# A change to a kernel

A Trainium2 kernel in raw Bass. Each change is traced through the code before it is run; then its result is given, and at the end why.

## The inputs

From the reference program:

~~~python
kernel_name = 'mk_gnn_resnorm_d1_gnn_r64_184bc8'
_drawn_inputs = setup_inputs
def setup_inputs(seed: int=0):
    np.random.seed(seed)
    _w = jnp.asarray
    def _rec_inputs():
        import jax
        import jax.numpy as jnp
        _gk = jax.random.key(seed)
        x = -0.0003713 + 1 * jax.random.normal(jax.random.fold_in(_gk, 1), (50000, 256), jnp.float32)
        src = jax.random.randint(jax.random.fold_in(_gk, 2), (25000,), 0, 50000, jnp.int32)
        dst = jnp.minimum((50000 * jax.random.uniform(jax.random.fold_in(_gk, 3), (25000,)) ** 2.0).astype(jnp.int32), 49999)
        _o = jnp.argsort(dst, stable=True)
        src = src[_o]
        dst = dst[_o]
        return (x, src, dst)
    x, src, dst = _rec_inputs()
    def _L0_gnn_setup():
        import jax, jax.numpy as jnp
        import numpy as np
        N = 50000
        E = 500000
        D = 256
        key = jax.random.key(seed)
        ks = jax.random.split(key, 12)
        s = 0.02
        x = jax.random.normal(ks[0], (N, D), dtype=jnp.float32)
        edge_index = jax.random.randint(ks[1], (2, E), 0, N, dtype=jnp.int64)
        W1 = jax.random.normal(ks[2], (D, 2 * D), dtype=jnp.float32) * s
        b1 = jax.random.normal(ks[3], (D,), dtype=jnp.float32) * s
        W2 = jax.random.normal(ks[4], (D, D), dtype=jnp.float32) * s
        b2 = jax.random.normal(ks[5], (D,), dtype=jnp.float32) * s
        w_ih = jax.random.normal(ks[6], (3 * D, D), dtype=jnp.float32) * s
        w_hh = jax.random.normal(ks[7], (3 * D, D), dtype=jnp.float32) * s
        b_ih = jax.random.normal(ks[8], (3 * D,), dtype=jnp.float32) * s
        b_hh = jax.random.normal(ks[9], (3 * D,), dtype=jnp.float32) * s
        gamma = jnp.ones((D,), dtype=jnp.float32)
        beta = jnp.zeros((D,), dtype=jnp.float32)
        return {'x': x, 'edge_index': edge_index, 'W1': W1, 'b1': b1, 'W2': W2, 'b2': b2, 'w_ih': w_ih, 'w_hh': w_hh, 'b_ih': b_ih, 'b_hh': b_hh, 'gamma': gamma, 'beta': beta}
    _L0_gnn_all = _L0_gnn_setup()
    _L0_gnn_in = {k: v for k, v in _L0_gnn_all.items() if k in ('W1', 'b1', 'W2', 'b2', 'w_ih', 'w_hh', 'b_ih', 'b_hh', 'gamma', 'beta')}
    del _L0_gnn_all
    return {'x': x, 'src': src, 'dst': dst, 'L0_gnn_W1': _L0_gnn_in['W1'], 'L0_gnn_b1': _L0_gnn_in['b1'], 'L0_gnn_W2': _L0_gnn_in['W2'], 'L0_gnn_b2': _L0_gnn_in['b2'], 'L0_gnn_w_ih': _L0_gnn_in['w_ih'], 'L0_gnn_w_hh': _L0_gnn_in['w_hh'], 'L0_gnn_b_ih': _L0_gnn_in['b_ih'], 'L0_gnn_b_hh': _L0_gnn_in['b_hh'], 'L0_gnn_gamma': _L0_gnn_in['gamma'], 'L0_gnn_beta': _L0_gnn_in['beta']}
def setup_inputs(seed=0):
    import zlib
    import numpy as np
    out = dict(_drawn_inputs(seed))
    spreads = {'L0_gnn_gamma': (1.0, 0.2), 'L0_gnn_beta': (0.0, 0.1)}
    factors = {'L0_gnn_W1': 7.12,
     'L0_gnn_b1': 8.0,
     'L0_gnn_W2': 6.92,
     'L0_gnn_b2': 8.0,
     'L0_gnn_w_ih': 6.696,
     'L0_gnn_b_ih': 5.35,
     'L0_gnn_b_hh': 8.0}
    for name, (base, spread) in spreads.items():
        noise = np.random.default_rng([zlib.crc32(name.encode()), seed]).standard_normal(out[name].shape)
        drawn = base * np.exp(spread * noise) if base else spread * noise
        out[name] = jnp.asarray(drawn.astype(out[name].dtype))
    for name, factor in factors.items():
        out[name] = (out[name] * factor).astype(out[name].dtype)
    return out
~~~

## The kernel

This version passes the check below. Parts that the changes do not touch are left out, as marked.

~~~python
from contextlib import ExitStack
import numpy as np
import concourse.bass as bass
from concourse import mybir
P = 128
D = 256
KC = D // P
G3 = 3 * D
NODES = 50000
EDGES = 25000
BLOCKS = 392
PAIRS = BLOCKS // 2
NODES_PAD = BLOCKS * P
TILES = 196
EDGES_PAD = TILES * P
QUAD = 4
SPAN = QUAD * P
LAG = 2 * QUAD
QU = 4
TURNS = PAIRS // QU
XE = 4
EU = 4
LOC = G3
HALF = G3 + 4
ROW = 2 * HALF
SLOTS = P - 2
# ... lines 27 to 29 left out
T_LOW = 8
CODE_EXP = 127 + 10 - 24
EPS_LN = 1e-5
EPS_CNT = 1e-8
C_IDENT, C_LOWER, C_UPTO, C_IOTA = 0, P, 2 * P, 3 * P
# ... lines 35 to 52 left out
def gnn_layer(nc, x, xt, src, dst, w1t, b1, w2, b2, wiht, whht, bih, bhh, gamma, beta, consts, out):
    f32, f32r, i32 = mybir.dt.float32, mybir.dt.float32r, mybir.dt.int32
# ... lines 55 to 57 left out
    with ctx:
        def sb(name, shape, dt=f32, until=ctx):
            return until.enter_context(nc.sbuf_tensor(name, shape, dt))
        def sem(name):
            return ctx.enter_context(nc.semaphore(name))
# ... lines 63 to 66 left out
        counts = nc.dram_tensor("counts", [2, BLOCKS * P], f32, kind="Internal").ap()
        cst = sb("cst", [P, C_ALL])
        ident = cst[:, C_IDENT:C_IDENT + P]
# ... lines 70 to 73 left out
        srci, dsti = sb("srci", [P, TILES], i32), sb("dsti", [P, TILES], i32)
        blkf, locf, ranks = (sb(n, [P, TILES]) for n in ("blkf", "locf", "ranks"))
        slot_row = sb("slot_row", [P, BLOCKS], i32)
        slot_used = sb("slot_used", [P, BLOCKS])
        rcount = sb("rcount", [P, BLOCKS])
        whh = sb("whh", [P, KC, G3])
        bias_hn = sb("bias_hn", [P, D], f32r)
# ... lines 81 to 86 stand in the diff
        levels = sb("levels", [1, 1], i32)
        early = ExitStack()
        before, put = sb("before", [P, ROW], f32r, until=early), sb("put", [P, ROW], f32r, until=early)
        total = sb("total", [P, 2, G3], until=early)
        bias_c, bias_gate = sb("bias_c", [P, G3], until=early), sb("bias_gate", [P, G3], until=early)
        edges_of, at_least_1 = sb("edges_of", [P, BLOCKS], until=early), sb("at_least_1", [P, BLOCKS], until=early)
        count_rows = sb("count_rows", [P, 4, 2, P], until=early)
# ... lines 94 to 104 stand in the diff
        rank = sb("rank", [P, 2], until=early)
        picked = sb("picked", [P, BLOCKS], fp16, until=early)
        setup = ExitStack()
        stage = sb("stage", [P, 2 * KC, D], until=setup)
# ... lines 109 to 129 stand in the diff
        uu, yy = sb("uu", [P, QU, 2 * D]), sb("yy", [P, QU, 2 * D])
        pn = [ctx.enter_context(nc.psum_tensor(f"banks{i}", [P, 2, 2, 512], f32)) for i in range(2)]
        pe_t, p_cum = pn[0][:, 0, 0, :], pn[0][:, 0, 1, :]
        p_tab, p_cnt = pn[0][:, 1, 0, :], pn[0][:, 1, 1, :]
        p_hid, p_g = pn[1][:, 0, :, :], pn[1][:, 1, :, :]
        ld_e, ld_c, ld_w1, ld_w = sem("ld_e"), sem("ld_c"), sem("ld_w1"), sem("ld_w")
        idx_ready, w1_hi, w1_ready = sem("idx_ready"), sem("w1_hi"), sem("w1_ready")
        b2_ready, wc_mm, wc_hi, wc_lo = sem("b2_ready"), sem("wc_mm"), sem("wc_hi"), sem("wc_lo")
        rb_mm, rb_cp, rb_step, rb_ready = sem("rb_mm"), sem("rb_cp"), sem("rb_step"), sem("rb_ready")
        cn_ready, cn_mm, cn_cp, cn_put = sem("cn_ready"), sem("cn_mm"), sem("cn_cp"), sem("cn_put")
        idx_now = sem("idx_now")
        got_src, got_dst, e_stored = sems("got_src", XE), sems("got_dst", XE), sems("e_stored", EU)
        e_xt, e_hi, e_lo = sem("e_xt"), sem("e_hi"), sem("e_lo")
        e_hid, e_sil, e_sh, e_sl = sems("e_hid", KC), sems("e_sil", KC), sems("e_sh", KC), sems("e_sl", KC)
        e_g, e_gh, e_gl, e_loc = sems("e_g", 2), sems("e_gh", 2), sems("e_gl", 2), sem("e_loc")
        e_oh, e_cum, e_rank, e_one, e_tab = (sem(n) for n in ("e_oh", "e_cum", "e_rank", "e_one", "e_tab"))
        pool_passed, dve_passed, sp_passed = sem("pool_passed"), sem("dve_passed"), sem("sp_passed")
        t_step, tab_ready, rc_step, rc_ready = sem("t_step"), sem("tab_ready"), sem("rc_step"), sem("rc_ready")
        node_const, mg_zero = sem("node_const"), sem("mg_zero")
        lv_top, lv_row, lv_ready = sem("lv_top"), sem("lv_row"), sem("lv_ready")
        v_init, v_cn = sem("v_init"), sem("v_cn")
        v_zero, v_oh, v_tab, v_step, v_rows = (sem(n) for n in ("v_zero", "v_oh", "v_tab", "v_step", "v_rows"))
# ... lines 152 to 157 left out
        S = {n: sem(n) for n in names}
        def need(eng, s, value):
            if not isinstance(value, int) or value > 0:
                eng.wait_ge(s, value)
        def need_apart(eng, passed, s, value):
            need(eng, s, value)
            eng.sem_inc(passed)
# ... lines 165 to 168 left out
        def quad(g, u):
            return g * 2 + u // QUAD
        def has_tile(g, u):
            return not isinstance(g, int) or 0 <= slot(g, u) < TILES
        def has_quad(g, u):
# ... lines 174 to 187 stand in the diff
            return q // 2 + 1 if isinstance(q, int) else (q - u) // 2 + u // 2 + 1
        def node_turns(eng, parts, first, last):
            def step(q, u):
                for part, lag in parts:
                    if not isinstance(q, int) or 0 <= q + lag < PAIRS:
                        part(q + lag, (u + lag) % QU)
            head = QU * (-(min(lag for _, lag in parts) // QU) + 1)
            tail = PAIRS - QU * -(-max(lag for _, lag in parts) // QU)
            for q in range(first, head):
                step(q, q % QU)
            with eng.Fori(head // QU, tail // QU) as g:
                for u in range(QU):
                    step(g * QU + u, u)
            for q in range(tail, PAIRS + last):
                step(q, q % QU)
        block = ctx.enter_context(nc.Block())
        W_LOADS = 12
# ... lines 205 to 210 stand in the diff
            sp.dma_start(dsti[:, :], dst.rearrange("(p t) -> p t", p=P)).then_inc(ld_e, 16)
# ... lines 212 to 228 stand in the diff
            def store_messages(g, u):
                g, u = ago(g, u, LAG)
                if has_tile(g, u):
                    t = slot(g, u)
                    sp.wait_ge(e_gl[0], t + 1)
                    sp.wait_ge(e_gl[1], t + 1)
                    sp.wait_ge(e_loc, t + 1)
# ... lines 236 to 254 stand in the diff
                        sp.dma_start(sums[h][bass.ds(q * P, P), :], put[:, :].bitcast(f32)).then_inc(v_put, 16)
                        need_apart(sp, sp_passed, v_put, q * 32 + (16 * h + 16))
                sp.wait_ge(cn_put, 32 * len(CHUNKS))
                with sp.Fori(0, n_levels) as lv:
                    with sp.Fori(0, PAIRS) as q:
                        for h in range(2):
                            n = lv * BLOCKS + q * 2 + h
                            sp.dma_start(before[:, :].bitcast(f32), sums[h][bass.ds(q * P, P), :]).then_inc(v_prev, 16)
                            need_apart(sp, sp_passed, v_add, n + 1)
                            sp.dma_start(sums[h][bass.ds(q * P, P), :], put[:, :].bitcast(f32)).then_inc(v_put, 16)
# ... lines 265 to 287 left out
        def gather(dst_tile, table, rows, done, bound=None):
# ... lines 289 to 293 left out
        def _(pool):
            last_row = pool.to_reg(EDGES_PAD - 1)
            pool.wait_ge(ld_e, 32)
            def gather_edges(t0, turn_no, side):
# ... lines 298 to 300 left out
                nc.gpsimd.tensor_copy(src_now[:, side, :], srci[:, bass.ds(t0, XE)]).then_inc(idx_now, 1)
                nc.gpsimd.tensor_copy(dst_now[:, side, :], dsti[:, bass.ds(t0, XE)]).then_inc(idx_now, 1)
                pool.wait_ge(idx_now, 2 * turn_no + 2)
                for u in range(XE):
                    need_apart(pool, pool_passed, e_xt, t0 + (u - XE + 1))
                    gather(xsrc[:, u, :], src_now[:, side, u:u + 1], x, got_src[u])
                    gather(xdst[:, u, :], dst_now[:, side, u:u + 1], x, got_dst[u])
            E_TURNS = TILES // XE
            gather_edges(0, 0, 0)
            nc.gpsimd.memset(halves[:, :], -0.5).then_inc(node_const, 1)
# ... lines 311 to 320 stand in the diff
                    nc.gpsimd.tensor_copy(rows_now[:, 2 * u:2 * u + 4], slot_row[:, bass.ds(2 * q, 4)])\
                        .then_inc(idx_now, 1)
                    pool.wait_ge(idx_now, 2 * E_TURNS + duo(q, u))
                def gather_rows(q, u):
                    if u % 2 == 0 and not summed:
                        copy_rows(q, u)
                    for h in range(2):
                        to = mg[:, u, h, :].bitcast(f32)
                        need_apart(pool, pool_passed, S[f"n_sg{h}"], q - QU + 1)
                        if summed:
                            nc.gpsimd.dma_start(to, sums[h][bass.ds(q * P, P), :])\
                                .then_inc(got_m[2 * u + h], 16)
# ... lines 333 to 339 stand in the diff
                        .then_inc(S["n_xb"], 1)
                def inv_std1(q, u):
                    if u % 2 == 1:
                        pool.wait_ge(S["n_v1"], duo(q, u))
                        need(pool, S["n_u"], q - QU + 1)
# ... lines 345 to 347 left out
                            in1=halves[:, :], op=ALU.pow).then_inc(S["n_r1"], 1)
                def inv_std2(q, u):
                    pool.wait_ge(S["n_v2"], q + 1)
# ... lines 351 to 357 stand in the diff
            with pool.If(n_levels > 1):
                with pool.Fori(0, n_levels) as lv:
                    with pool.Fori(0, BLOCKS) as b:
                        n = lv * BLOCKS + b
                        pool.wait_ge(v_rows, lv + 1)
# ... lines 363 to 367 left out
                pool.wait_ge(tab_ready, 2)
# ... lines 369 to 372 left out
        def _(act):
# ... lines 374 to 392 left out
            def edge_message_hi(g, u, part):
                t = slot(g, u)
                n0, n1 = ((0, 2 * D), (2 * D, G3))[part]
# ... lines 396 to 398 left out
            def edge_slot(g, u):
# ... lines 400 to 407 left out
            for n in range(QUAD):
                edge_slot(0, n)
            for i in range(KC):
                act.wait_ge(wc_mm, i + 1)
                for c, (n0, n1) in enumerate(((0, 2 * D), (2 * D, G3))):
                    nc.scalar.activation(wsh[:, i, n0:n1], (p_hid, p_g)[i][:, c, 0:n1 - n0], ACT.Copy).then_inc(wc_hi, 1)
# ... lines 414 to 424 stand in the diff
                nc.scalar.activation(rz[:, u % 2, h, :], pn[u % 2][:, h, 0, :], ACT.Sigmoid).then_inc(S[f"n_rz{h}"], 1)
            def gates0(q, u):
                gates(q, u, 0)
# ... lines 428 to 435 left out
            def tanh(q, u):
                act.wait_ge(S["n_npre"], q + 1)
                need(act, S["n_xn"], q - 1)
                nc.scalar.activation(nt[:, u % 2, :], npre[:, u % 2, :], ACT.Tanh).then_inc(S["n_tanh"], 1)
            def last_norm(q, u):
                act.wait_ge(S["n_nmr"], q + 1)
                need(act, n_stored[u], 16 * nth(q, u))
                for h in range(2):
                    last = nc.scalar.activation(yy[:, u, h * D:(h + 1) * D], uu[:, u, h * D:(h + 1) * D],
                                                ACT.Identity, bias=nmr[:, u, h:h + 1], scale=rs2[:, u, h:h + 1])
                last.then_inc(S["n_y"], 1)
            def squares(q, u):
                act.wait_ge(S["n_nm2"], q + 1)
                need(act, S["n_v2"], q - QU + 1)
                need(act, n_stored[u], 16 * nth(q, u))
                for h in range(2):
# ... lines 452 to 461 stand in the diff
        def _(dve):
            dve.wait_ge(ld_e, 32)
            dve.wait_ge(ld_c, 16)
# ... lines 465 to 468 left out
            nc.vector.tensor_copy(blocks[:, :], cst[:, C_BLOCK:C_BLOCK + BLOCKS]).then_inc(idx_ready, 1)
            nc.vector.tensor_scalar(iota1[:, :], cst[:, C_IOTA:C_IOTA + P], 1.0, None, ALU.add).then_inc(idx_ready, 1)
            nc.vector.tensor_scalar(pairi[:, :], srci[:, :], 8, None, ALU.arith_shift_right).then_inc(idx_ready, 1)
            nc.vector.tensor_scalar(parity[:, :], srci[:, :], 1, None, ALU.bitwise_and).then_inc(idx_ready, 1)
            nc.vector.tensor_scalar(place[:, :], srci[:, :], 1, None, ALU.arith_shift_right).then_inc(idx_ready, 1)
            nc.vector.memset(ones[:, :].bitcast(f32), 1.0).then_inc(idx_ready, 1)
            nc.vector.memset(ranks[:, :], 0.0).then_inc(idx_ready, 1)
# ... lines 476 to 480 left out
            nc.vector.scalar_tensor_tensor(out=blkf[:, :], in0=pairf[:, :], scalar=2.0, in1=parityf[:, :],
                                           op0=ALU.mult, op1=ALU.add).then_inc(idx_ready, 1)
            nc.vector.tensor_scalar(locf[:, :], loci[:, :], 1.0, None, ALU.add).then_inc(idx_ready, 1)
            dve.wait_ge(idx_ready, N_IDX)
# ... lines 485 to 494 stand in the diff
                dve.wait_ge(e_hi, t + 1)
                need(dve, e_hid[1], k - 1)
                nc.vector.tensor_tensor(el[at], pe_t.rearrange("p (c e) -> p c e", c=2 * KC), eh[at].bitcast(f32),
                                        ALU.subtract).then_inc(e_lo, 1)
            def edge_block(g, u):
                t = slot(g, u)
                need(dve, e_tab, t - 1)
# ... lines 502 to 528 left out
            def edge_message_lo(g, u, part):
                t = slot(g, u)
                n0, n1 = ((0, 2 * D), (2 * D, G3))[part]
# ... lines 532 to 537 left out
            def edge_slot(g, u):
# ... lines 539 to 545 left out
                if u % 2 == 1 and has_quad(*ago(g, u, QUAD)):
# ... lines 547 to 549 left out
                    edge_local(g, u)
                    edge_message_lo(g, u, 0)
                    edge_message_lo(g, u, 1)
# ... lines 553 to 589 stand in the diff
                nc.vector.tensor_scalar(low, code, 13, T_LOW - 1, ALU.arith_shift_right, ALU.bitwise_and)\
# ... lines 591 to 628 stand in the diff
                nc.vector.memset(put[:, :].bitcast(f32), 0.0).then_inc(v_zero, 1)
                dve.wait_ge(v_zero, 1)
                nc.vector.tensor_copy(put[:, LOC:LOC + 1], cst[:, C_PART:C_PART + 1]).then_inc(v_zero, 1)
                dve.wait_ge(v_cn, 1)
                for r in range(2):
                    for c in range(len(CHUNKS)):
                        last = nc.vector.tensor_scalar(count_rows[:, c, r, :], cst[:, C_IOTA:C_IOTA + P], float(SLOTS + r),
                                                       None, ALU.is_equal)
                    last.then_inc(v_zero, 1)
                def first_sums(b, stored):
# ... lines 639 to 646 left out
                    nc.vector.tensor_copy(put[:, 0:G3], total[:, 1, :]).then_inc(v_acc, 1)
                    dve.wait_ge(v_acc, b * 3 + 3)
                    nc.vector.tensor_tensor(put[:, HALF:HALF + G3], total[:, 1, :], put[:, 0:G3].bitcast(f32),
                                            ALU.subtract).then_inc(v_init, 1)
# ... lines 651 to 653 left out
                with dve.Fori(0, n_levels) as lv:
                    with dve.Fori(0, TILES) as t:
                        dve.wait_ge(v_tab, lv * TILES + t + 1)
                        nc.vector.tensor_scalar(ohb[:, 0, :], blocks[:, :], blkf[:, bass.ds(t, 1)], None,
                                                ALU.is_equal).then_inc(v_oh, 1)
                        nc.vector.tensor_scalar(oha[:, 0, :], slots[:, :], ranks[:, bass.ds(t, 1)],
# ... lines 660 to 666 stand in the diff
                        n = lv * BLOCKS + b
                        dve.wait_ge(v_got, n * 16 + 16)
                        nc.vector.tensor_scalar(oh[:, 0, 0, :], iota1[:, :], mg[:, 0, 0, LOC:LOC + 1].bitcast(f32),
                                                slot_used[:, bass.ds(b, 1)], ALU.is_equal, ALU.mult)\
# ... lines 671 to 676 left out
                        dve.wait_ge(v_acc, n * 3 + (3 * BLOCKS + 1))
# ... lines 678 to 686 left out
            def one_hot(q, u):
                for h in range(2):
                    need(dve, S[f"n_sg{h}"], q - QU + 1)
                    dve.wait_ge(got_m[2 * u + h], 16 * (nth(q, u) + 1))
                    last = nc.vector.tensor_scalar(oh[0:SLOTS, u, h, :], iota1[0:SLOTS, :],
# ... lines 692 to 740 left out
            def var_eps2(q, u):
# ... lines 742 to 749 left out
            def stats1(q, u):
                dve.wait_ge(S["n_xn"], q + 1)
                for h in range(2):
                    last = nc.vector.bn_stats(st1[:, u, h, :], xn[:, u, h * D:(h + 1) * D])
                last.then_inc(S["n_s1"], 1)
            def aggregate1(q, u):
                need_apart(dve, dve_passed, S["n_s1"], q + 1)
                for h in range(2):
                    last = nc.vector.bn_aggr(ag1[:, u, h, :], st1[:, u, h, :])
                last.then_inc(S["n_a1"], 1)
            def var_eps1(q, u):
                if u % 2 == 1:
# ... lines 762 to 770 stand in the diff
                return nc.tensor.matmul(out_, lhsT, rhs, start=start, stop=stop, skip_group_check=skip)
            pe.wait_ge(ld_c, 16)
            pe.wait_ge(idx_ready, N_IDX)
            def edge_transpose(g, u):
                t, nth_ = slot(g, u), quad(g, u) + 1
                pe.wait_ge(got_src[u % XE], 16 * nth_)
                pe.wait_ge(got_dst[u % XE], 16 * nth_)
                need(pe, e_lo, t)
                for c in range(2 * KC):
                    tile = (xsrc if c < KC else xdst)[:, u % XE, (c % KC) * P:(c % KC + 1) * P]
                    last = nc.tensor.transpose(pe_t[:, c * P:(c + 1) * P], tile, ident)
                last.then_inc(e_xt, 1)
# ... lines 783 to 807 left out
            def edge_project(g, u):
# ... lines 809 to 812 left out
                for part, (n0, n1) in enumerate(((0, 2 * D), (2 * D, G3))):
                    need(pe, e_gl[part], t)
                    o = p_g[:, part, 0:n1 - n0]
                    for m in range(KC):
# ... lines 817 to 819 left out
                        last = mm(o, l, wsh[:, m, n0:n1], False, m == KC - 1, True)
                    last.then_inc(e_g[part], 1)
            def edge_slot(g, u):
# ... lines 823 to 832 left out
            for n in range(QUAD):
                edge_slot(0, n)
            pe.wait_ge(ld_w, 16 * W_LOADS)
            for i in range(KC):
                for c, (n0, n1) in enumerate(((0, 2 * D), (2 * D, G3))):
                    for o in range(KC):
                        last = mm((p_hid, p_g)[i][:, c, 0:n1 - n0], w2s[:, o, i * P:(i + 1) * P], wih[:, o, n0:n1],
# ... lines 840 to 873 stand in the diff
            with pe.If(n_levels > 1):
                pe.sem_inc(v_tab)
                pe.sem_inc(v_sum)
                with pe.Fori(0, n_levels) as lv:
                    def level_tile(t, first):
                        pe.wait_ge(v_oh, (lv * TILES + t) * 2 + 2)
                        mm(p_tab[:, 0:BLOCKS], oha[:, 0, :], ohb[:, 0, :], first, True, True).then_inc(v_tab, 1)
# ... lines 881 to 883 left out
                    with pe.Fori(0, BLOCKS) as b:
                        pe.wait_ge(v_one, lv * BLOCKS + b + 1)
# ... lines 886 to 910 left out
def kernel(x, src, dst, L0_gnn_W1, L0_gnn_b1, L0_gnn_W2, L0_gnn_b2, L0_gnn_w_ih, L0_gnn_w_hh,
# ... lines 912 to 931 left out
    for name, a in ins.items():
        arrays[f"in_{name}"] = a
        args.append(nc.dram_tensor(f"in_{name}", a.shape, mybir.dt.from_np(a.dtype), kind="ExternalInput").ap())
    args.append(nc.dram_tensor("out_y", (NODES_PAD, D), mybir.dt.float32, kind="ExternalOutput").ap())
# ... lines 936 to 938 left out
~~~

## The check

Each version is built for the chip and then run in the instruction-level simulator with its race detector on. The run must end, and the outputs must be finite and agree with the reference within bounds. A version can fail by a data race, a semaphore race, a deadlock, NaN or inf, wrong values, a read of memory that it has not written, or a refusal by the build. The simulator fills memory that was never written with NaN and refuses most reads of bytes that still belong to an earlier tile. The race detector takes semaphore waits and drains, with what follows from them, as order. Queue order serves between TensorE's matmuls and transposes, except in the row-tile case below; on another engine it does not order a compute instruction's write after an earlier compute instruction's read, whatever the distance. It also counts as data races, when nothing orders them, two engines on one PSUM bank and 32-partition quadrant, reads included; two matmuls from different row tiles of one tiling mode into one bank and quadrant; and two Pool instructions in which different Q7 cores both read or both write the same 16 partitions, the cores being counted from each operand's start partition. A wait on an engine's compute instruction covers its earlier compute instructions. Most reads of SBUF or PSUM bytes last written under another tensor's name are refused, padding included.

## Change 1, to the kernel above

~~~diff
--- before.py
+++ after.py
@@ -81,6 +81,7 @@
         bias_rows = sb("bias_rows", [P, ROW], f32r)
         ones = sb("ones", [P, P], f32r)
         gammab, betab = sb("gammab", [P, D]), sb("betab", [P, 2 * D])
+        warm = sb("warm", [P, 1])
         rows_now = sb("rows_now", [P, 2 * QU], i32)
         halves = sb("halves", [P, 4])
         top, levf, levi = sb("top", [P, 1]), sb("levf", [1, 1]), sb("levi", [1, 1], i32)
@@ -94,11 +95,11 @@
         slot_bits, slot_parts = sb("slot_bits", [P, 3, BLOCKS], i32, until=early), sb("slot_parts", [P, 4, BLOCKS], until=early)
         eh, el = (sb(n, [P, 2, 2 * KC, SPAN], f32r, until=early) for n in ("eh", "el"))
         sil = sb("sil", [P, KC, SPAN], until=early)
+        w1h, w1l = (sb(n, [P, 2 * KC, D], f32r, until=early) for n in ("w1h", "w1l"))
+        xsrc, xdst = (sb(n, [P, XE, D], until=early) for n in ("xsrc", "xdst"))
         silh, sill = (sb(n, [P, 2, KC, SPAN], f32r, until=early) for n in ("silh", "sill"))
-        w1h, w1l = (sb(n, [P, 2 * KC, D], f32r, until=early) for n in ("w1h", "w1l"))
         wsh, wsl = sb("wsh", [P, KC, G3], f32r, until=early), sb("wsl", [P, KC, G3], f32r, until=early)
         b1s = sb("b1s", [P, KC], until=early)
-        xsrc, xdst = (sb(n, [P, XE, D], until=early) for n in ("xsrc", "xdst"))
         src_now, dst_now = sb("src_now", [P, 2, XE], i32, until=early), sb("dst_now", [P, 2, XE], i32, until=early)
         ohb, oha = sb("ohb", [P, 2, BLOCKS], fp16, until=early), sb("oha", [P, 2, P], fp16, until=early)
         ohl = sb("ohl", [P, 2, P], fp16, until=early)
@@ -109,21 +110,19 @@
         w2s, b2s = sb("w2s", [P, KC, D], until=setup), sb("b2s", [P, KC], until=setup)
         b2b = sb("b2b", [P, KC, P], until=setup)
         wih = sb("wih", [P, KC, G3], until=setup)
-        brow = sb("brow", [1, 6 * D], until=setup)
         parity, place, pairi, loci = (sb(n, [P, TILES], i32, until=setup) for n in ("parity", "place", "pairi", "loci"))
         pairf, parityf = sb("pairf", [P, TILES], until=setup), sb("parityf", [P, TILES], until=setup)
-        b_hi, b_lo = sb("b_hi", [P, D], f32r, until=setup), sb("b_lo", [P, D], until=setup)
-        c_hi, c_lo = sb("c_hi", [P, G3], f32r, until=setup), sb("c_lo", [P, G3], until=setup)
         setup.close()
         msg = sb("msg", [P, EU, ROW], f32r, until=early)
         early.close()
         xs, xts = sb("xs", [P, QU, 2 * D]), sb("xts", [P, QU, 2 * D])
         xb, xn = sb("xb", [P, QU, 2 * D]), sb("xn", [P, QU, 2 * D])
+        nt, diff, zd = (sb(n, [P, 2, 2 * D]) for n in ("nt", "diff", "zd"))
         mg = sb("mg", [P, QU, 2, ROW], f32r)
         oh = sb("oh", [P, QU, 2, P], f32r)
         rz = sb("rz", [P, 2, 2, 2 * D])
         rhn, npre = sb("rhn", [P, 2, 2, D]), sb("npre", [P, 2, 2 * D])
-        nt, diff, zd, tg = (sb(n, [P, 2, 2 * D]) for n in ("nt", "diff", "zd", "tg"))
+        tg = sb("tg", [P, 2, 2 * D])
         st1, ag1 = sb("st1", [P, QU, 2, 6]), sb("ag1", [P, QU, 2, 2])
         usum, nm2, sq2 = (sb(n, [P, QU, 2]) for n in ("usum", "nm2", "sq2"))
         ve1, ve2, rs1, rs2, nmr = (sb(n, [P, QU, 2]) for n in ("ve1", "ve2", "rs1", "rs2", "nmr"))
@@ -174,14 +173,18 @@
             return not isinstance(g, int) or 0 <= quad(g, u) < TILES // QUAD
         EDGE_SLOTS = TILES + LAG
         EDGE_HEAD = 12
-        def edge_slots(eng, part, first=0):
+        def edge_slots(eng, part, first=0, also=None):
             for n in range(first, EDGE_HEAD):
                 part(n // 8, n % 8)
+                if also is not None:
+                    also(n)
             with eng.Fori(1, TILES // 8 - 1) as g:
                 for v in range(8):
                     part(g + (4 + v) // 8, (4 + v) % 8)
             for n in range(TILES - 8, EDGE_SLOTS):
                 part(n // 8, n % 8)
+                if also is not None:
+                    also(n)
         def nth(q, u):
             return (q if isinstance(q, int) else q - u) // QU + (0 if isinstance(q, int) else u // QU)
         def duo(q, u):
@@ -205,6 +208,10 @@
         N_IDX = 16
         RB_STEPS = 9
         CHUNKS = ((0, P), (P, 2 * P), (2 * P, 3 * P), (3 * P, BLOCKS))
+        def store_counts(eng, c):
+            b0, b1 = CHUNKS[c]
+            eng.dma_start(counts[:, b0 * P:b1 * P].rearrange("r (b l) -> b r l", l=P),
+                          count_rows[0:b1 - b0, c, :, :]).then_inc(cn_put, 16)
         @block.sync
         def _(sp):
             sp.dma_start(srci[:, :], src.rearrange("(p t) -> p t", p=P)).then_inc(ld_e, 16)
@@ -212,17 +219,16 @@
             sp.dma_start(cst[:, :], consts).then_inc(ld_c, 16)
             sp.dma_start(stage[:, :, :], w1t.rearrange("(k p) n -> p k n", p=P)).then_inc(ld_w1, 16)
             row = "(a n) -> a n"
-            more = [(wih[:, :, :], wiht.rearrange("(k p) n -> p k n", p=P)),
-                    (w2s[:, :, :], w2.rearrange("(k p) n -> p k n", p=P)),
-                    (brow[:, 0:3 * D], bih.rearrange(row, a=1)),
-                    (brow[:, 3 * D:6 * D], bhh.rearrange(row, a=1)),
+            more = [(b2s[:, k:k + 1], b2[k * P:(k + 1) * P].rearrange("(p a) -> p a", a=1)) for k in range(KC)]
+            more += [(b1s[:, k:k + 1], b1[k * P:(k + 1) * P].rearrange("(p a) -> p a", a=1)) for k in range(KC)]
+            more += [(w2s[:, :, :], w2.rearrange("(k p) n -> p k n", p=P)),
+                    (wih[:, :, :], wiht.rearrange("(k p) n -> p k n", p=P)),
                     (whh[:, :, :], whht.rearrange("(k p) n -> p k n", p=P)),
+                    (bias_gate[:, :], bih.rearrange(row, a=1).to_broadcast([P, G3])),
+                    (total[:, 0, :], bhh.rearrange(row, a=1).to_broadcast([P, G3])),
                     (gammab[:, :], gamma.rearrange(row, a=1).to_broadcast([P, D])),
                     (betab[:, 0:D], beta.rearrange(row, a=1).to_broadcast([P, D])),
                     (betab[:, D:2 * D], beta.rearrange(row, a=1).to_broadcast([P, D]))]
-            for k in range(KC):
-                more.append((b2s[:, k:k + 1], b2[k * P:(k + 1) * P].rearrange("(p a) -> p a", a=1)))
-                more.append((b1s[:, k:k + 1], b1[k * P:(k + 1) * P].rearrange("(p a) -> p a", a=1)))
             for a, b in more:
                 sp.dma_start(a, b).then_inc(ld_w, 16)
             assert len(more) == W_LOADS
@@ -236,19 +242,14 @@
                     sp.dma_start(messages[bass.ds(t * P, P), :], msg[:, u % EU, :].bitcast(f32))\
                         .then_inc(e_stored[u % EU], 16)
             edge_slots(sp, store_messages)
-            def store_counts():
-                for c, (b0, b1) in enumerate(CHUNKS):
-                    sp.dma_start(counts[:, b0 * P:b1 * P].rearrange("r (b l) -> b r l", l=P),
-                                 count_rows[0:b1 - b0, c, :, :]).then_inc(cn_put, 16)
-            sp.wait_ge(cn_cp, 2)
-            store_counts()
             sp.wait_ge(lv_ready, 1)
             n_levels = sp.value_load(levels[0:1, 0:1], min_val=1, max_val=MAX_LEVELS)
             with sp.If(n_levels > 1):
                 sp.wait_ge(cn_put, 16 * len(CHUNKS))
                 sp.sem_inc(v_cn)
                 sp.wait_ge(v_zero, 4)
-                store_counts()
+                for c in range(len(CHUNKS)):
+                    store_counts(sp, c)
                 with sp.Fori(0, PAIRS) as q:
                     for h in range(2):
                         sp.wait_ge(v_init, q * 2 + (h + 1))
@@ -311,10 +312,17 @@
             with pool.Fori(0, E_TURNS // 2) as g:
                 for side in range(2):
                     gather_edges((g * 2 + (side + 1)) * XE, g * 2 + (side + 1), (side + 1) % 2)
+            pool.wait_ge(rb_ready, 2)
+            for m in range(KC):
+                pool.wait_ge(e_hid[m], TILES // QUAD)
+                pool.wait_ge(e_sl[m], TILES // QUAD)
+            for u in range(QU // 2, QU):
+                for h in range(2):
+                    nc.gpsimd.tensor_copy(mg[:, u, h, :], bias_rows[:, :].bitcast(f32)).then_inc(mg_zero, 1)
+            pool.wait_ge(tab_ready, 1)
+            pool.wait_ge(mg_zero, 2 * QU)
             for u in range(EU):
                 pool.wait_ge(e_stored[u], 16 * (TILES // EU))
-            pool.wait_ge(tab_ready, 1)
-            pool.wait_ge(mg_zero, 2 * QU)
             def node_stage(summed):
                 def copy_rows(q, u):
                     need(pool, S["n_oh"], q - QU + 2)
@@ -333,7 +341,7 @@
                         else:
                             gather(to, rows_now[:, 2 * u + h:2 * u + h + 1], messages, got_m[2 * u + h], last_row)
                 def add_beta(q, u):
-                    pool.wait_ge(S["n_rz1"], min(q + 2, PAIRS) if isinstance(q, int) else q + 2)
+                    pool.wait_ge(S["n_a1"], min(q + 2, PAIRS) if isinstance(q, int) else q + 2)
                     need(pool, S["n_u"], q - QU + 1)
                     pool.wait_ge(got_x[u], 16 * (nth(q, u) + 1))
                     nc.gpsimd.tensor_tensor(out=xb[:, u, :], in0=xs[:, u, :], in1=betab[:, :], op=ALU.add)\
@@ -351,7 +359,7 @@
                     need(pool, S["n_y"], q - QU + 1)
                     nc.gpsimd.tensor_tensor(out=rs2[:, u, :], in0=ve2[:, u, :], in1=halves[:, 0:2], op=ALU.pow)\
                         .then_inc(S["n_r2"], 1)
-                node_turns(pool, ((add_beta, -2), (gather_rows, 4), (inv_std1, -2), (inv_std2, -5)), first=-4, last=5)
+                node_turns(pool, ((gather_rows, 4), (inv_std1, -2), (inv_std2, -5), (add_beta, -2)), first=-4, last=5)
             pool.wait_ge(ld_w, 16 * W_LOADS)
             pool.wait_ge(lv_ready, 1)
             n_levels = pool.value_load(levels[0:1, 0:1], min_val=1, max_val=MAX_LEVELS)
@@ -414,11 +422,29 @@
             act.wait_ge(rb_mm, 1)
             nc.scalar.activation(bias_c[:, 0:2 * D], p_hid[:, 0, :], ACT.Copy).then_inc(rb_cp, 1)
             nc.scalar.activation(bias_c[:, 2 * D:G3], p_hid[:, 1, 0:D], ACT.Copy).then_inc(rb_cp, 1)
-            nc.scalar.activation(bias_gate[:, 0:2 * D], p_g[:, 0, :], ACT.Copy).then_inc(rb_cp, 1)
-            nc.scalar.activation(bias_gate[:, 2 * D:G3], p_g[:, 1, 0:D], ACT.Copy).then_inc(rb_cp, 1)
-            nc.scalar.activation(b_hi[:, :], p_g[:, 1, D:2 * D], ACT.Copy).then_inc(rb_cp, 1)
-            act.wait_ge(rb_ready, 1)
-            edge_slots(act, edge_slot, first=QUAD)
+            def tail(n):
+                if n == TILES + 4:
+                    act.wait_ge(rb_ready, 2)
+                    for m in range(KC):
+                        act.wait_ge(e_hid[m], TILES // QUAD)
+                        act.wait_ge(e_sl[m], TILES // QUAD)
+                if n >= TILES + 4:
+                    k = n - TILES - 4
+                    nc.scalar.activation(mg[:, k // 2, k % 2, :], bias_rows[:, :].bitcast(f32), ACT.Copy).then_inc(mg_zero, 1)
+                if n == TILES + 5:
+                    for r, bank in enumerate((p_cnt, p_tab)):
+                        act.wait_ge(cn_mm, r + 1)
+                        by_chunk = bank.rearrange("p (c l) -> p c l", l=P)
+                        nc.scalar.activation(count_rows[:, 0:3, r, :], by_chunk[:, 0:3, :], ACT.Copy).then_inc(cn_cp, 1)
+                        nc.scalar.activation(count_rows[0:BLOCKS - 3 * P, 3, r, :], by_chunk[0:BLOCKS - 3 * P, 3, :], ACT.Copy)\
+                            .then_inc(cn_cp, 1)
+                if n == TILES + 6:
+                    act.wait_ge(cn_cp, 4)
+                    for c in range(len(CHUNKS)):
+                        store_counts(act, c)
+            edge_slots(act, edge_slot, first=QUAD, also=tail)
+            act.wait_ge(ld_c, 16)
+            nc.scalar.activation(warm[:, :], ident[:, 0:1], ACT.Sigmoid)
             def gates(q, u, h):
                 act.wait_ge(S[f"n_g{h}"], q + 1)
                 need(act, S["n_zd"], q - 1)
@@ -452,10 +478,6 @@
                     last = nc.scalar.activation(yy[:, u, h * D:(h + 1) * D], uu[:, u, h * D:(h + 1) * D], ACT.Square,
                                                 bias=nm2[:, u, h:h + 1], accum_out=sq2[:, u, h:h + 1])
                 last.then_inc(S["n_sq2"], 1)
-            for r in range(2):
-                act.wait_ge(cn_mm, r + 1)
-                nc.scalar.activation(count_rows[:, :, r, :], p_hid[:, r, :].rearrange("p (c l) -> p c l", l=P), ACT.Copy)\
-                    .then_inc(cn_cp, 1)
             act.wait_ge(rc_ready, 1)
             node_turns(act, ((last_norm, -6), (tanh, -1), (gates0, 0), (mean_scale, 1), (squares, -4), (gates1, 0)), first=-1, last=7)
         @block.vector
@@ -485,10 +507,6 @@
             dve.wait_ge(w1_hi, 1)
             nc.vector.tensor_tensor(w1l[:, :, :], stage[:, :, :], w1h[:, :, :].bitcast(f32), ALU.subtract)\
                 .then_inc(w1_ready, 1)
-            dve.wait_ge(ld_w, 16 * W_LOADS)
-            for k in range(KC):
-                nc.vector.tensor_scalar(b2b[:, k, :], ones[:, :].bitcast(f32), b2s[:, k:k + 1], None, ALU.mult)\
-                    .then_inc(b2_ready, 1)
             def edge_lo(g, u):
                 t, k = slot(g, u), quad(g, u)
                 at = (slice(None), u // QUAD, slice(None), slice(u % QUAD * P, (u % QUAD + 1) * P))
@@ -553,37 +571,19 @@
             edge_block(0, 0)
             for n in range(QUAD):
                 edge_slot(0, n)
+            dve.wait_ge(ld_w, 16 * W_LOADS)
+            for k in range(KC):
+                nc.vector.tensor_scalar(b2b[:, k, :], ones[:, :].bitcast(f32), b2s[:, k:k + 1], None, ALU.mult)\
+                    .then_inc(b2_ready, 1)
             for i in range(KC):
                 for c, (n0, n1) in enumerate(((0, 2 * D), (2 * D, G3))):
                     dve.wait_ge(wc_hi, 2 * i + c + 1)
                     nc.vector.tensor_tensor(wsl[:, i, n0:n1], (p_hid, p_g)[i][:, c, 0:n1 - n0],
                                             wsh[:, i, n0:n1].bitcast(f32), ALU.subtract).then_inc(wc_lo, 1)
-            dve.wait_ge(rb_cp, 5)
-            nc.vector.memset(bias_rows[:, :].bitcast(f32), 0.0).then_inc(rb_step, 1)
-            nc.vector.tensor_tensor(b_lo[:, :], p_g[:, 1, D:2 * D], b_hi[:, :].bitcast(f32), ALU.subtract).then_inc(rb_step, 1)
-            nc.vector.tensor_scalar(c_lo[:, :], bias_c[:, :], ident[:, SLOTS:SLOTS + 1], None, ALU.mult).then_inc(rb_step, 1)
-            dve.wait_ge(rb_step, 3)
-            nc.vector.tensor_scalar(b_lo[:, :], b_lo[:, :], ident[:, 1:2], None, ALU.mult).then_inc(rb_step, 1)
-            nc.vector.scalar_tensor_tensor(out=c_lo[:, :], in0=bias_gate[:, :], scalar=ident[:, P - 1:P], in1=c_lo[:, :],
-                                           op0=ALU.mult, op1=ALU.add).then_inc(rb_step, 1)
-            dve.wait_ge(rb_step, 5)
-            nc.vector.scalar_tensor_tensor(out=bias_hn[:, :], in0=b_hi[:, :].bitcast(f32), scalar=ident[:, 0:1],
-                                           in1=b_lo[:, :], op0=ALU.mult, op1=ALU.add).then_inc(rb_step, 1)
-            nc.vector.tensor_copy(c_hi[:, :], c_lo[:, :]).then_inc(rb_step, 1)
-            dve.wait_ge(rb_step, 7)
-            nc.vector.tensor_copy(bias_rows[:, 0:G3], c_hi[:, :].bitcast(f32)).then_inc(rb_step, 1)
-            nc.vector.tensor_tensor(bias_rows[:, HALF:HALF + G3], c_lo[:, :], c_hi[:, :].bitcast(f32), ALU.subtract)\
-                .then_inc(rb_step, 1)
-            dve.wait_ge(rb_step, RB_STEPS)
-            nc.vector.memset(b_lo[:, :], 0.0).then_inc(rb_ready, 1)
-            nc.vector.memset(msg[:, :, LOC:HALF].bitcast(f32), 0.0).then_inc(node_const, 1)
-            nc.vector.memset(msg[:, :, HALF + G3:ROW].bitcast(f32), 0.0).then_inc(node_const, 1)
-            dve.wait_ge(node_const, 3)
-            edge_slots(dve, edge_slot, first=QUAD)
-            def make_table(step, n, done):
-                code = p_tab[:, 0:BLOCKS].bitcast(i32)
-                high, low, place_ = (slot_bits[:, k, :] for k in range(3))
-                empty, first, row, summed = (slot_parts[:, k, :] for k in range(4))
+            code = p_tab[:, 0:BLOCKS].bitcast(i32)
+            high, low, place_ = (slot_bits[:, k, :] for k in range(3))
+            empty, first_row, row, summed = (slot_parts[:, k, :] for k in range(4))
+            def table_fields(step):
                 nc.vector.tensor_scalar(slot_used[:, :], p_tab[:, 0:BLOCKS], 0.0, None, ALU.is_gt).then_inc(step, 1)
                 nc.vector.tensor_scalar(empty, p_tab[:, 0:BLOCKS], 0.0, EMPTY, ALU.is_equal, ALU.mult).then_inc(step, 1)
                 nc.vector.tensor_scalar(high, code, 23, None, ALU.arith_shift_right).then_inc(step, 1)
@@ -591,38 +591,78 @@
                     .then_inc(step, 1)
                 nc.vector.tensor_scalar(place_, code, 16, P - 1, ALU.arith_shift_right, ALU.bitwise_and)\
                     .then_inc(step, 1)
+            def table_rows(step, n, done):
                 dve.wait_ge(step, n + 5)
-                nc.vector.tensor_scalar(first, high, float(-CODE_EXP), float(T_LOW * P), ALU.add, ALU.mult)\
+                nc.vector.tensor_scalar(first_row, high, float(-CODE_EXP), float(T_LOW * P), ALU.add, ALU.mult)\
                     .then_inc(step, 1)
                 nc.vector.scalar_tensor_tensor(out=row, in0=low, scalar=float(P), in1=place_,
                                                op0=ALU.mult, op1=ALU.add).then_inc(step, 1)
                 dve.wait_ge(step, n + 7)
-                nc.vector.tensor_tensor(summed, first, row, ALU.add).then_inc(step, 1)
+                nc.vector.tensor_tensor(summed, first_row, row, ALU.add).then_inc(step, 1)
                 dve.wait_ge(step, n + 8)
                 nc.vector.tensor_tensor(slot_row[:, :], summed, empty, ALU.add).then_inc(done, 1)
             TABLE_STEPS = 8
-            dve.wait_ge(e_one, 3 * TILES)
-            nc.vector.reduce_max(top[:, :], ranks[:, :], axis=mybir.AxisListType.X).then_inc(lv_top, 1)
-            dve.wait_ge(e_tab, TILES)
-            make_table(t_step, 0, tab_ready)
-            nc.vector.tensor_copy(edges_of[:, :], p_cnt[:, 0:BLOCKS]).then_inc(cn_ready, 1)
-            nc.vector.tensor_scalar(at_least_1[:, :], p_cnt[:, 0:BLOCKS], 1.0, None, ALU.max).then_inc(cn_ready, 1)
-            dve.wait_ge(cn_ready, 2)
-            nc.vector.tensor_scalar(rcount[:, :], at_least_1[:, :], EPS_CNT, None, ALU.add).then_inc(rc_step, 1)
-            dve.wait_ge(lv_row, 1)
-            nc.vector.reduce_max(levf[:, :], p_cum[0:1, 0:P], axis=mybir.AxisListType.X).then_inc(lv_top, 1)
-            dve.wait_ge(lv_top, 2)
-            nc.vector.tensor_scalar(levi[:, :], levf[:, :], 521.0, 65536.0, ALU.mult, ALU.add).then_inc(lv_top, 1)
-            dve.wait_ge(lv_top, 3)
-            nc.vector.tensor_scalar(levels[:, :], levi[:, :], 16, None, ALU.arith_shift_right).then_inc(lv_ready, 1)
-            dve.wait_ge(rc_step, 1)
-            nc.vector.reciprocal(rcount[:, :], rcount[:, :]).then_inc(rc_ready, 1)
-            dve.wait_ge(e_g[1], TILES)
-            for u in range(EU):
-                dve.wait_ge(e_stored[u], 16 * (TILES // EU))
-            for u in range(QU):
-                for h in range(2):
-                    nc.vector.tensor_copy(mg[:, u, h, :], bias_rows[:, :].bitcast(f32)).then_inc(mg_zero, 1)
+            hn_all, c_lo, c_hi = total[:, 0, 2 * D:G3], total[:, 1, :], put[:, 0:G3]
+            b_hi, b_lo = before[:, 0:D], before[:, D:2 * D].bitcast(f32)
+            def bias_step(n):
+                if n == QUAD:
+                    nc.vector.memset(bias_rows[:, :].bitcast(f32), 0.0).then_inc(rb_step, 1)
+                    nc.vector.tensor_copy(b_hi, hn_all).then_inc(rb_step, 1)
+                if n == QUAD + 1:
+                    dve.wait_ge(rb_mm, 1)
+                    nc.vector.memset(msg[:, :, LOC:HALF].bitcast(f32), 0.0).then_inc(node_const, 1)
+                    nc.vector.memset(msg[:, :, HALF + G3:ROW].bitcast(f32), 0.0).then_inc(node_const, 1)
+                    nc.vector.tensor_tensor(bias_gate[:, 0:2 * D], bias_gate[:, 0:2 * D], total[:, 0, 0:2 * D], ALU.add)\
+                        .then_inc(rb_step, 1)
+                    dve.wait_ge(rb_step, 2)
+                    nc.vector.tensor_tensor(b_lo, hn_all, b_hi.bitcast(f32), ALU.subtract).then_inc(rb_step, 1)
+                if n == QUAD + 2:
+                    dve.wait_ge(rb_cp, 2)
+                    nc.vector.tensor_scalar(c_lo, bias_c[:, :], ident[:, SLOTS:SLOTS + 1], None, ALU.mult).then_inc(rb_step, 1)
+                    dve.wait_ge(rb_step, 4)
+                    nc.vector.tensor_scalar(b_lo, b_lo, ident[:, 1:2], None, ALU.mult).then_inc(rb_step, 1)
+                if n == QUAD + 3:
+                    dve.wait_ge(node_const, 3)
+                    dve.wait_ge(rb_step, 6)
+                    nc.vector.scalar_tensor_tensor(out=c_lo, in0=bias_gate[:, :], scalar=ident[:, P - 1:P], in1=c_lo,
+                                                   op0=ALU.mult, op1=ALU.add).then_inc(rb_step, 1)
+                    nc.vector.scalar_tensor_tensor(out=bias_hn[:, :], in0=b_hi.bitcast(f32), scalar=ident[:, 0:1],
+                                                   in1=b_lo, op0=ALU.mult, op1=ALU.add).then_inc(rb_ready, 1)
+                if n == QUAD + 4:
+                    dve.wait_ge(rb_step, 7)
+                    nc.vector.tensor_copy(c_hi, c_lo).then_inc(rb_step, 1)
+                if n == QUAD + 5:
+                    dve.wait_ge(rb_step, 8)
+                    nc.vector.tensor_copy(bias_rows[:, 0:G3], c_hi.bitcast(f32)).then_inc(rb_step, 1)
+                if n == QUAD + 6:
+                    dve.wait_ge(rb_step, 9)
+                    nc.vector.tensor_tensor(bias_rows[:, HALF:HALF + G3], c_lo, c_hi.bitcast(f32), ALU.subtract)\
+                        .then_inc(rb_ready, 1)
+            def tail(n):
+                bias_step(n)
+                if n == TILES + 1:
+                    dve.wait_ge(e_one, 3 * TILES)
+                    nc.vector.reduce_max(top[:, :], ranks[:, :], axis=mybir.AxisListType.X).then_inc(lv_top, 1)
+                    dve.wait_ge(e_tab, TILES)
+                    nc.vector.tensor_copy(edges_of[:, :], p_cnt[:, 0:BLOCKS]).then_inc(cn_ready, 1)
+                    nc.vector.tensor_scalar(at_least_1[:, :], p_cnt[:, 0:BLOCKS], 1.0, None, ALU.max).then_inc(cn_ready, 1)
+                if n == TILES + 2:
+                    table_fields(t_step)
+                if n == TILES + 3:
+                    table_rows(t_step, 0, tab_ready)
+                if n == TILES + 4:
+                    dve.wait_ge(cn_ready, 2)
+                    nc.vector.tensor_scalar(rcount[:, :], at_least_1[:, :], EPS_CNT, None, ALU.add).then_inc(rc_step, 1)
+                    dve.wait_ge(lv_row, 1)
+                    nc.vector.reduce_max(levf[:, :], p_cum[0:1, 0:P], axis=mybir.AxisListType.X).then_inc(lv_top, 1)
+                    dve.wait_ge(lv_top, 2)
+                    nc.vector.tensor_scalar(levi[:, :], levf[:, :], 521.0, 65536.0, ALU.mult, ALU.add).then_inc(lv_top, 1)
+                    dve.wait_ge(lv_top, 3)
+                    nc.vector.tensor_scalar(levels[:, :], levi[:, :], 16, None, ALU.arith_shift_right).then_inc(lv_ready, 1)
+                if n == TILES + 5:
+                    dve.wait_ge(rc_step, 1)
+                    nc.vector.reciprocal(rcount[:, :], rcount[:, :]).then_inc(rc_ready, 1)
+            edge_slots(dve, edge_slot, first=QUAD, also=tail)
             dve.wait_ge(lv_ready, 1)
             n_levels = dve.value_load(levels[0:1, 0:1], min_val=1, max_val=MAX_LEVELS)
             with dve.If(n_levels > 1):
@@ -660,7 +700,8 @@
                                                 cst[:, bass.ds(C_CODE + t, 1)], ALU.is_equal, ALU.mult)\
                             .then_inc(v_oh, 1)
                     dve.wait_ge(v_tab, lv * TILES + TILES + 1)
-                    make_table(v_step, lv * (TABLE_STEPS + 1), v_rows)
+                    table_fields(v_step)
+                    table_rows(v_step, lv * (TABLE_STEPS + 1), v_rows)
                     nc.vector.tensor_scalar(ranks[:, :], ranks[:, :], float(-SLOTS), None, ALU.add).then_inc(v_step, 1)
                     need_apart(dve, dve_passed, v_step, (lv + 1) * (TABLE_STEPS + 1))
                     with dve.Fori(0, BLOCKS) as b:
@@ -762,9 +803,9 @@
                     dve.wait_ge(S["n_a1"], q + 1)
                     nc.vector.tensor_scalar(ve1[:, u - 1:u + 1, :], ag1[:, u - 1:u + 1, :, 1], EPS_LN, None, ALU.add)\
                         .then_inc(S["n_v1"], 1)
-            node_turns(dve, ((gated_h, -1), (n_input, -1), (var_eps2, -5), (residual, -4), (one_hot, 3), (minus_mean, -4),
+            node_turns(dve, ((gated_h, -1), (n_input, -1), (var_eps2, -5), (residual, -4), (one_hot, 2), (minus_mean, -4),
                              (subtract_n, -1), (z_diff, -1), (x_new, -1), (scale_gamma, -3), (stats1, -1), (shift, -5),
-                             (aggregate1, -1), (var_eps1, -1)), first=-3, last=5)
+                             (aggregate1, -1), (var_eps1, -1)), first=-2, last=5)
         @block.tensor
         def _(pe):
             def mm(out_, lhsT, rhs, start, stop, skip=False):
@@ -840,34 +881,36 @@
                                   o == 0, o == KC - 1)
                 last.then_inc(wc_mm, 1)
             pe.wait_ge(b2_ready, KC)
-            one = ones[0:1, :].bitcast(f32)
-            pe.wait_ge(wc_lo, 4)
+            pe.wait_ge(wc_lo, 2)
             for c, (n0, n1) in enumerate(((0, 2 * D), (2 * D, G3))):
                 for o in range(KC):
-                    mm(p_hid[:, c, 0:n1 - n0], b2b[:, o, :], wih[:, o, n0:n1], o == 0, o == KC - 1)
-            mm(p_g[:, 0, :], one, brow[:, 0:2 * D], True, False)
-            mm(p_g[:, 0, :], one, brow[:, 3 * D:5 * D], False, True)
-            mm(p_g[:, 1, 0:D], one, brow[:, 2 * D:3 * D], True, True)
-            mm(p_g[:, 1, D:2 * D], one, brow[:, 5 * D:6 * D], True, True).then_inc(rb_mm, 1)
+                    last = mm(p_hid[:, c, 0:n1 - n0], b2b[:, o, :], wih[:, o, n0:n1], o == 0, o == KC - 1)
+            last.then_inc(rb_mm, 1)
             pe.wait_ge(w1_ready, 1)
-            pe.wait_ge(rb_ready, 1)
-            edge_slots(pe, edge_slot, first=QUAD)
+            pe.wait_ge(rb_cp, 2)
+            pe.wait_ge(wc_lo, 4)
+            def tail(n):
+                if n == TILES + 3:
+                    pe.wait_ge(lv_top, 1)
+                    mm(p_cum[0:1, 0:P], top[:, :], ident, True, True).then_inc(lv_row, 1)
+                if n == TILES + 4:
+                    pe.wait_ge(cn_ready, 2)
+                    pe.wait_ge(tab_ready, 1)
+                    for of, bank in ((edges_of, p_cnt), (at_least_1, p_tab)):
+                        for c, (b0, b1) in enumerate(CHUNKS):
+                            last = nc.tensor.transpose(bank[0:b1 - b0, c * P:(c + 1) * P], of[:, b0:b1], ident)
+                        last.then_inc(cn_mm, 1)
+            edge_slots(pe, edge_slot, first=QUAD, also=tail)
+            pe.wait_ge(rb_ready, 2)
             def segment_products(h, set_, one_hots, rows):
                 for part, (n0, n1) in enumerate(((0, 2 * D), (2 * D, G3))):
                     o = set_[:, h, part, 0:n1 - n0]
                     mm(o, one_hots, rows[:, n0:n1], True, False, True)
                     last = mm(o, one_hots, rows[:, HALF + n0:HALF + n1], False, True, True)
                 return last
-            pe.wait_ge(cn_ready, 2)
-            pe.wait_ge(e_sh[1], TILES // QUAD)
-            for r, of in enumerate((edges_of, at_least_1)):
-                for c, (b0, b1) in enumerate(CHUNKS):
-                    last = nc.tensor.transpose(p_hid[0:b1 - b0, r, c * P:(c + 1) * P], of[:, b0:b1], ident)
-                last.then_inc(cn_mm, 1)
-            pe.wait_ge(lv_top, 1)
-            mm(p_cum[0:1, 0:P], top[:, :], ident, True, True).then_inc(lv_row, 1)
             pe.wait_ge(lv_ready, 1)
             pe.wait_ge(rc_ready, 1)
+            pe.wait_ge(cn_cp, 4)
             for part in range(2):
                 pe.wait_ge(e_gl[part], TILES)
             n_levels = pe.value_load(levels[0:1, 0:1], min_val=1, max_val=MAX_LEVELS)
~~~

### Trace

1. Hunks in order.
 - Adds `warm`.
 - Reorders `w1h/w1l`, `xsrc/xdst` and `silh/sill`.
 - Drops `brow`, `b_hi`, `b_lo`, `c_hi`, `c_lo`; moves `nt,diff,zd` in front of `mg`.
 - `edge_slots` gains `also`; `store_counts` becomes shared.
 - SP load list reordered; first counts store moves to ACT.
 - Pool fills `mg` 2..3; `add_beta` waits `n_a1` and goes last in its turn.
 - ACT tail fills `mg` 0..1, evacuates counts and stores them; warm-up Sigmoid.
 - DVE: `b2b` moved, bias work spread over slots 4..10, table and levels over slots 197..201; `one_hot` lag 3 to 2.
 - PE: bias rows no longer by matmul; count transposes go to `p_cnt`/`p_tab`.

2. Does `mg` now land on live early bytes? Early offsets: `before`, `put` to 12352; `total` 18496; `bias_c`, `bias_gate` 24640; `edges_of`, `at_least_1` 27776; `count_rows` 31872; `slot_bits`, `slot_parts` 42848; `eh` 59232; `el` 75616; `sil` 79712; `w1h/w1l` 87904; `xsrc/xdst` 96096; `silh/sill` 112480. Node side: `xs`..`xn` to 32768, `nt,diff,zd` to 45056, `mg` 45056..94464, 12352 per u. ACT's u=0,1 cover 45056..69760, only `eh` and `el`. Pool's u=2,3 reach 94464, over `el`, `sil`, `w1h/w1l`, `xsrc` and part of `xdst`. `silh` starts at 96096, beyond.

3. Who still uses those bytes? Both engines wait `e_hid[m]` and `e_sl[m]` at 49 for both m. `e_hid` at 49 follows PE's last hidden products, so `eh`, `el`, `w1h`, `w1l` and, through the earlier transposes, `xsrc/xdst` are read out. `e_sl` closes `sil`. PE took `got_src/got_dst`, so gather writes are covered as well. The projects of slots 200..203 read `silh/sill`, untouched.

4. `mg_zero`: ACT n=200..203 gives k=0..3, that is `mg` (0,0),(0,1),(1,0),(1,1); Pool adds four. Total 8 equals `2 * QU`.

5. Bias chain counts. Slot 4: `rb_step` 1,2. Slot 5: 3, wait 2, 4. Slot 6: `c_lo` 5, wait 4, scaled `b_lo` 6. Slot 7: wait 6, `c_lo` 7, `bias_hn` gives `rb_ready` 1. Slot 8: wait 7, `c_hi` 8. Slot 9: wait 8, copy 9. Slot 10: wait 9, low half, `rb_ready` 2. Every DVE read of a DVE result has its wait. `bias_gate` starts as b_ih, and its first 2D columns gain b_hh; `hn_all` is the last third of b_hh. These are the old sums. Consumers on PE, ACT and Pool wait `rb_ready` 2.

6. Loads: 2+2+2+1+2+3 = 12 = `W_LOADS`. DVE waits them before `b2b`; ACT's use of `b1s` follows `wc_mm`, which PE issues after `ld_w`.

7. `msg` overlays the setup area. DVE clears its spare columns at slot 5 after `rb_mm` 1. That matmul ends the reads of `wih` and `b2b`; PE took `b2_ready` first, which DVE raises after its `stage` and index reads, so DVE's own old reads come back covered. `node_const` 3 is awaited at slot 7, while the first message tile is written at slot 8 (LAG 8).

8. PSUM at the head: bias products overwrite `p_hid` after `wc_lo` 2, and DVE waited `wc_hi` 1,2 before. `p_hid` is reused after `rb_cp` 2, `p_g` after `wc_lo` 4. Closed by those three waits.

9. Tail: can it deadlock? DVE 197 waits `e_one` 588 and `e_tab` 196. The slot bodies are partly left out; `edge_block` waits `e_tab` at t-1 for a one-slot-ahead block, so a tile's table work ends about one slot after it. PE 199 waits `lv_top` 1 (DVE 197). PE 200 waits `cn_ready` 2 (DVE 197) and `tab_ready` (DVE 199). DVE 200 waits `lv_row` (PE 199). ACT 200 waits `e_sl[1]`, by the odd-slot rule at DVE 199. ACT 201 waits `cn_mm` (PE 200). Projects at PE 200 need messages from slot 199. Every edge points to an earlier slot, or to the same slot without a return edge.

10. Count banks. `p_cnt` is overwritten after `cn_ready` 2, when DVE has read it; `p_tab` after `tab_ready`, raised after `table_fields`. ACT reads `p_cnt` after `cn_mm` 1 while PE may write `p_tab`: different banks. Chunk 3 has 8 blocks; ACT copies only partitions 0..7 there, and the store takes `0:b1-b0`, so nothing unwritten is read. PE's later use of the banks waits `cn_cp` 4, the four increments.

11. Counts store: ACT waits `cn_cp` 4, then four DMAs give 64. Block 0 holds about 25000·sqrt(128/50000) = 1265 edges against 126 slots, so the levels branch runs. SP waits 64 before `v_cn`, and DVE rewrites `count_rows` only after it; SP's second batch then reaches 128. One semaphore, but batches separated by a full wait.

12. Removed DVE waits on `e_stored` and `e_g`. `yy` lies at about 127.7K..135.9K over `msg`. Its writers on ACT follow DVE results, which follow `got_m`; Pool issues those gathers after waiting every `e_stored` at 16·49. DVE's writes of `oh` over `xdst/silh` come after `got_m` or `v_got`, the same chain. `put` is cleared after `lv_row`, which follows `lv_top` and so the earlier DVE read of `c_hi`.

13. `nt,diff,zd` over `slot_bits/slot_parts`: the last table step raises `v_rows`; Pool waits it before gathering, and DVE waits `v_got`. Ordered.

14. Pool turn q: gather(q+4) waits `n_sg` q+1; `inv_std2(q-5)` waits `n_v2` of DVE turn q; `add_beta(q-2)` waits `n_a1` q, raised by `aggregate1(q-1)` in DVE turn q. DVE's `shift(q-5)` precedes that and of Pool's work can need only `inv_std2`, now ahead of `add_beta`. Residual at DVE turn q uses xb of q-4, made at Pool turn q-2. At the end, `min(q+2, PAIRS)` with q=195 asks 196, which exists. No cycle is visible.

15. `one_hot` lag 2 with first=-2 starts at pair 0; tail stays 196-4 = 192. It needs rows gathered two Pool turns earlier, and `oh` is still guarded by `n_sg`. PE's turn body is left out.

16. `warm` reads `ident` after `ld_c` and has no reader. Its ACT write is harmless. Pool's fill is SBUF to SBUF with all operands at partition 0, legal.

17. Weighing. No fault certain or likely was found. The riskiest new access is the early fill of `mg` over `eh/el/sil/w1/xsrc` while edge work still runs; it is closed by `act.wait_ge(e_hid[m], TILES // QUAD)` with its `e_sl` twin, and by the byte bound 94464 < 96096. Remaining doubt lies in slot bodies left out, for the tail waits. The forecast is a pass.

Verdict before the run: it passes the check (chance of passing: 81 in 100).

### Result

The version passed the check. It also gave the right result on a Trainium2 chip.

## Why change 1 passed

A near version read memory that it had not written, or went out of bounds:

~~~text
RuntimeError: Attempt to read data for sbuf tensor wih (id: 67) accessed memory that's potentially conflicting with
  - msg (line 60, 
~~~

From that version to this one:

~~~diff
--- before.py
+++ after.py
@@ -435,8 +435,10 @@
                     for r, bank in enumerate((p_cnt, p_tab)):
                         act.wait_ge(cn_mm, r + 1)
-                        nc.scalar.activation(count_rows[:, :, r, :], bank.rearrange("p (c l) -> p c l", l=P), ACT.Copy)\
+                        by_chunk = bank.rearrange("p (c l) -> p c l", l=P)
+                        nc.scalar.activation(count_rows[:, 0:3, r, :], by_chunk[:, 0:3, :], ACT.Copy).then_inc(cn_cp, 1)
+                        nc.scalar.activation(count_rows[0:BLOCKS - 3 * P, 3, r, :], by_chunk[0:BLOCKS - 3 * P, 3, :], ACT.Copy)\
                             .then_inc(cn_cp, 1)
                 if n == TILES + 6:
-                    act.wait_ge(cn_cp, 2)
+                    act.wait_ge(cn_cp, 4)
                     for c in range(len(CHUNKS)):
                         store_counts(act, c)
@@ -579,7 +581,4 @@
                     nc.vector.tensor_tensor(wsl[:, i, n0:n1], (p_hid, p_g)[i][:, c, 0:n1 - n0],
                                             wsh[:, i, n0:n1].bitcast(f32), ALU.subtract).then_inc(wc_lo, 1)
-            nc.vector.memset(msg[:, :, LOC:HALF].bitcast(f32), 0.0).then_inc(node_const, 1)
-            nc.vector.memset(msg[:, :, HALF + G3:ROW].bitcast(f32), 0.0).then_inc(node_const, 1)
-            dve.wait_ge(node_const, 3)
             code = p_tab[:, 0:BLOCKS].bitcast(i32)
             high, low, place_ = (slot_bits[:, k, :] for k in range(3))
@@ -611,4 +610,7 @@
                     nc.vector.tensor_copy(b_hi, hn_all).then_inc(rb_step, 1)
                 if n == QUAD + 1:
+                    dve.wait_ge(rb_mm, 1)
+                    nc.vector.memset(msg[:, :, LOC:HALF].bitcast(f32), 0.0).then_inc(node_const, 1)
+                    nc.vector.memset(msg[:, :, HALF + G3:ROW].bitcast(f32), 0.0).then_inc(node_const, 1)
                     nc.vector.tensor_tensor(bias_gate[:, 0:2 * D], bias_gate[:, 0:2 * D], total[:, 0, 0:2 * D], ALU.add)\
                         .then_inc(rb_step, 1)
@@ -621,4 +623,5 @@
                     nc.vector.tensor_scalar(b_lo, b_lo, ident[:, 1:2], None, ALU.mult).then_inc(rb_step, 1)
                 if n == QUAD + 3:
+                    dve.wait_ge(node_const, 3)
                     dve.wait_ge(rb_step, 6)
                     nc.vector.scalar_tensor_tensor(out=c_lo, in0=bias_gate[:, :], scalar=ident[:, P - 1:P], in1=c_lo,
@@ -908,5 +911,5 @@
             pe.wait_ge(lv_ready, 1)
             pe.wait_ge(rc_ready, 1)
-            pe.wait_ge(cn_cp, 2)
+            pe.wait_ge(cn_cp, 4)
             for part in range(2):
                 pe.wait_ge(e_gl[part], TILES)
~~~

The likeliest place to break is `msg`. It is allocated after `setup.close()`, so it shares bytes with `wih`: by the printed sizes `msg` spans about 128224..152928 and `wih` about 135400..141544, relative to `before`. PE still reads `wih` in the bias products `mm(p_hid[:, c, 0:n1 - n0], b2b[:, o, :], wih[:, o, n0:n1], ...)`.

Before the change, `dve.wait_ge(rb_cp, 5)` stood ahead of the two `msg` memsets and implied that those matmuls were done. The change removes that wait. What keeps the order now is `dve.wait_ge(rb_mm, 1)` at `n == QUAD + 1`: the last bias product raises `rb_mm`, and a wait on it covers PE's earlier instructions.

The near version had both memsets straight after the `wsl` loop. There DVE had waited only `wc_hi`, which covers the first use of `wih`, not the bias products. The memsets could take the bytes under the name `msg` first, and the message names exactly that: a read of `wih` conflicting with `msg`. The bias products are the only printed read of `wih` that DVE's waits there leave uncovered. The repair also narrows the copy of the last count chunk to the eight partitions that the transposes write; the message is not about that.

The rule, that most reads of SBUF or PSUM bytes last written under another tensor's name are refused, comes from the check and the message. Chip behaviour of the near version: not run.

The trace in hindsight. The forecast was right. Step 7 decides it: it names `msg` over the setup area, the reads of `wih` and `b2b`, and `rb_mm` 1. Step 17 ranked the `mg` fill as riskiest instead; its bounds recount correctly (94464 below 96096).

Step 11 is false: "Block 0 holds about 25000·sqrt(128/50000) = 1265 edges ... so the levels branch runs". Blocks come from `srci` (`pairi` shifts by 8, `parity` takes bit 0), and the printed `src` is uniform: about 25000/392 = 64 edges per block, below 126. The branch is then likely untaken, unless the left-out wrapper swaps arguments. Even then 1265 would be wrong: a block takes every second node of 256, so block 0 would hold roughly 900 edges. Step 13's `v_rows` order would then rest on `tab_ready`.

Steps 7 (message slot), 9 and 15 leaned on left-out bodies; the pass settles those doubts for these inputs.

To carry over. When early writes to a buffer that reuses another tensor's bytes are moved, or a wait ahead of them is dropped, find the last read of the older tensor on every engine and a wait that covers that read, not just an earlier use of it.
